# A change to a kernel

A Trainium2 kernel in Tile for eight cores. Each change is traced through the code before it is run; then its result is given, and at the end why.

## The inputs

From the reference program:

~~~python
kernel_name = 'mk_perceiver_d1_seqx_r2_d97167'
~~~

The reference program's inputs, by name, type and shape, before any split over the cores:

~~~text
x: bfloat16 [2, 512, 512]
ctx_1024: bfloat16 [2, 8192, 512]
L0_xattn_hW: bfloat16 [512, 512]
L0_xattn_hb: bfloat16 [512]
L0_xattn_cW: bfloat16 [512, 512]
L0_xattn_cb: bfloat16 [512]
L0_xattn_qW: bfloat16 [512, 512]
L0_xattn_qb: bfloat16 [512]
L0_xattn_kW: bfloat16 [512, 512]
L0_xattn_kb: bfloat16 [512]
L0_xattn_vW: bfloat16 [512, 512]
L0_xattn_vb: bfloat16 [512]
L0_xattn_oW: bfloat16 [512, 512]
L0_xattn_ob: bfloat16 [512]
L0_attn_A_log: bfloat16 [512, 16]
L0_attn_B_param: bfloat16 [512, 16]
L0_attn_C_param: bfloat16 [512, 16]
L0_attn_log_dt: bfloat16 [512]
L0_attn_in_w: bfloat16 [1024, 512]
L0_attn_in_b: bfloat16 [1024]
L0_attn_out_w: bfloat16 [512, 512]
L0_attn_out_b: bfloat16 [512]
L0_attn_ln_g: bfloat16 [512]
L0_attn_ln_b: bfloat16 [512]
L0_ffn_gate_w: bfloat16 [512, 8]
L0_ffn_gate_b: bfloat16 [8]
L0_ffn_expert_w: bfloat16 [8, 512, 512]
L0_ffn_expert_b: bfloat16 [8, 512]
~~~

## The kernel

This version passes the check below. Parts that the changes do not touch are left out, as marked.

~~~python
import math
import numpy as np
import ml_dtypes
from concourse import mybir, bass
from concourse.libnrt import PhysicalAddress, get_dma_mask_from_physical, logical_to_physical_core_id
from concourse.kernels.custom_comms.operand import DstId, remote_transfer
Pool = mybir.EngineType.Pool
BF = mybir.dt.bfloat16
F32 = mybir.dt.float32
U32 = mybir.dt.uint32
ACT = mybir.ActivationFunctionType
OP = mybir.AluOpType
AX = mybir.AxisListType
SCALE = 1.0 / math.sqrt(512.0)
EPS = 1e-5
NPBF = ml_dtypes.bfloat16
def input_shard_spec():
    tok = ("core_b", "hbm")
    every = ("core_a", "core_b", "hbm")
    return {
        "x": ("core_a", tok, None),
        "ctx_1024": ("core_a", tok, None),
        "L0_xattn_oW": (every, None),
        "L0_attn_in_w": (every, None),
        "L0_attn_out_w": (every, None),
        "L0_attn_A_log": (tok, None),
        "L0_attn_B_param": (tok, None),
        "L0_attn_C_param": (tok, None),
        "L0_attn_log_dt": (tok,),
    }
def _phys(arm, r):
    lg = arm.logical - arm.logical % 8 + r
    return logical_to_physical_core_id(lg % 128, arm.node_id_4, trn_type="TRN2")
def _lanes(arm, peers, per):
    ps = arm.pa.phys
    free = {r: get_dma_mask_from_physical(ps, _phys(arm, r)) for r in peers}
    taken, got = 0, {}
    for r in sorted(peers, key=lambda r: (bin(free[r]).count("1"), r)):
        m = [e for e in range(16) if (free[r] & ~taken) >> e & 1][:per]
        assert len(m) == per
        got[r] = sum(1 << e for e in m)
        taken |= got[r]
    return got
def _send(cc, arm, moves, per, sem):
    lanes = _lanes(arm, list(moves), per)
    out = []
    for r, (src, dst) in moves.items():
        pa = PhysicalAddress.from_phys(_phys(arm, r), node_id=arm.node_id_4)
        out.append(remote_transfer(
            dst_ids=[DstId(rid=pa.rid, pnc=pa.pnc)], dma_engine_mask=lanes[r],
            remote_sem=sem.sem, src=src, dst=dst))
    cc.remote_dma_fused(out)
# ... lines 53 to 65 left out
def kernel(tc, ins, outs):
    nc = tc.nc
    I = lambda n: ins[n]
    X = lambda n: ins["L0_xattn_" + n]
    S = lambda n: ins["L0_attn_" + n]
    Mo = lambda n: ins["L0_ffn_" + n]
    out = outs[0]
    V, A, G, PE, SP = nc.vector, nc.scalar, nc.gpsimd, nc.tensor, nc.sync
    SPE = mybir.EngineType.SP
# ... lines 75 to 83 left out
    with tc.sbuf_pool(name="sb", bufs=1) as sb, \
# ... lines 85 to 91 left out
        def t(shape, dt, name, tag=None):
            return sb.tile(shape, dt, name=name, tag=tag or name)
        def bank(pool, shape, dt, name, tag):
            return pool.tile(shape, dt, name=name, tag=tag)
        def after(dma, ins_name):
            tc.add_manual_dep(dma.ins, ins_name, mybir.DependencyInfo(
                mybir.DependencyClass.Sync, mybir.DependencyReason.DATA))
            return dma
        x_sb = t([128, 512], BF, "x_sb")
        idb = t([128, 128], BF, "idb")
        hq = t([128, 2, 4, 512], BF, "hq", "A8")
        kc = t([128, 2, 4, 512], BF, "kc", "B8")
        ctxN = t([128, 16, 512], BF, "ctxN")
        bv = t([8, 128], BF, "bv")
        bv2 = t([20, 128], BF, "bv2")
        cst = t([128, 276], F32, "cst_sb")
        idf = cst[:, 148:276]
        ssm = t([16, 3, 128], BF, "ssm")
        ldt = t([16, 8], BF, "ldt")
        def wload(eng, src, dst):
            return eng.dma_start(out=dst, in_=src.rearrange("(c p) i -> p c i", p=128))
        def bload(eng, src, lo, n):
            b = bv[lo:lo + n, :] if lo < 8 else bv2[lo - 8:lo - 8 + n, :]
            eng.dma_start(out=b, in_=src.rearrange("(c p) -> c p", p=128))
        SP.dma_start(out=x_sb[:], in_=I("x")[0])
        A.dma_start(out=idb[:], in_=idb_d[:, :])
        hview = X("hW").rearrange("(c p) i -> p c i", p=128)
        SP.dma_start(out=hq[:, 0, 0:2], in_=hview[:, 0:2])
        SP.dma_start(out=hq[:, 0, 2:4], in_=hview[:, 2:4])
        wload(SP, X("qW"), hq[:, 1])
        bload(A, X("hb"), 0, 4)
        bload(A, X("qb"), 4, 4)
        A.preload_act_table_set("natural_log_exp_and_others")
        wload(SP, X("kW"), kc[:, 0])
        wload(SP, X("cW"), kc[:, 1])
        cview = I("ctx_1024")[0].rearrange("(p k) d -> p k d", k=16)
        for c in range(4):
            SP.dma_start(out=ctxN[:, 4 * c:4 * c + 4, :], in_=cview[:, 4 * c:4 * c + 4, :])
        G.dma_start(out=ldt[:], in_=S("log_dt").rearrange("(g c) -> g c", g=16))
        for k, nme in enumerate(("A_log", "B_param", "C_param")):
            G.dma_start(out=ssm[:, k, :], in_=S(nme).rearrange("(g c) n -> g (c n)", g=16))
        bload(G, X("vb"), 8, 4)
        bload(G, S("ln_g"), 12, 4)
        bload(G, S("ln_b"), 16, 4)
        bload(G, S("in_b"), 20, 8)
        G.dma_start(out=cst[:], in_=cst_d[:, :])
        hW, qW, kW, cW = hq[:, 0], hq[:, 1], kc[:, 0], kc[:, 1]
        qg = t([128, 4, 4, 128], BF, "qg")
        wg = t([128, 8, 1280], BF, "wg")
        orx = t([128, 3, 516], mybir.dt.uint16, "orx")
        urx = t([128, 4, 128], BF, "urx")
        yrx = t([128, 4, 128], BF, "yrx")
        frx = [t([128, 8, 256], BF, "frx0"), t([128, 8, 256], BF, "frx1")]
        epsc = t([128, 2], F32, "epsc")
        V.memset(epsc[:, 0:1], EPS)
        V.memset(epsc[:, 1:2], EPS * EPS)
        zero = t([128, 512], BF, "zero", "sh9")
        V.memset(zero[:], 0.0)
        pz = bank(psA, [128, 512], F32, "ps_warm", "a")
        for _ in range(7):
            PE.matmul(pz[:], zero[:, 0:128], zero[:], start=True, stop=True)
        with tc.collective(replica_groups=[list(range(8))],
                           shared_outs=[qg[:], wg[:], orx[:], urx[:], yrx[:], frx[0][:], frx[1][:]], sems=7) as cc:
            sQ, sW, sO, sU, sY, sF, sG = cc.sems
            def stats(src, name):
                st = wk.tile([128, 6], F32, name=name + "_st", tag="st")
                V.bn_stats(st[:], src)
                mv = t([128, 2], F32, name + "_mv")
                V.bn_aggr(mv[:], st[:])
                return mv
            def stats2(src, name):
                st = wk.tile([128, 2, 6], F32, name=name + "_st", tag="st2")
                for h in range(2):
                    V.bn_stats(st[:, h], src[:, 256 * h:256 * h + 256])
                mv = t([128, 2], F32, name + "_mv")
                V.bn_aggr(mv[:], st[:])
                return mv
            def rsqrt(var, mul, add, name):
                a = wk.tile([128, 1], F32, name=name + "_a", tag="rsq")
                A.activation(a[:], var, ACT.Ln, scale=mul, bias=epsc[:, add:add + 1])
                r = t([128, 1], F32, name)
                A.activation(r[:], a[:], ACT.Exp, scale=-0.5)
                return r
            def center(dst, src, mv, r):
                return V.tensor_scalar(dst, src, mv[:, 0:1], r[:], OP.subtract, OP.mult)
            def transp(src_of, n, ident, name, width=128, pool="t"):
                ps = bank({"t": psT, "s": psS, "a": psA}[pool], [128, n, width], BF, name, pool)
                for k in range(n):
                    PE.transpose(ps[:, k, :], src_of(k), ident)
                return ps
# ... lines 182 to 191 left out
            v3 = lambda ap: ap.rearrange("g (c n) -> g c n", c=8)
            def ssm_a():
                dtb = dt[:].unsqueeze(2).to_broadcast([16, 8, 16])
                A.activation(dt[:], ldt[:], ACT.Exp)
                A.activation(lc[:, 0, :], ssm[:, 0, :], ACT.Exp)
                G.tensor_scalar(dt[:], dt[:], 1e-4, 1.0, OP.max, OP.min)
                G.tensor_tensor(v3(lc[:, 0, :]), v3(lc[:, 0, :]), dtb, OP.mult)
                G.tensor_scalar(lc[:, 0, :], lc[:, 0, :], -1.0, math.log(1e-8), OP.mult, OP.max)
                G.tensor_scalar(lc[:, 0, :], lc[:, 0, :], -1e-8, None, OP.min)
                G.tensor_tensor(lc[:, 1, :], ssm[:, 2, :], ssm[:, 1, :], OP.mult)
                G.tensor_tensor(v3(lc[:, 1, :]), v3(lc[:, 1, :]), dtb, OP.mult)
            lam8 = lambda h, n: lct[:, 0, 8 * h:8 * h + 8].unsqueeze(2).to_broadcast([128, 8, n])
            j8 = cst[:, 0:128].unsqueeze(1).to_broadcast([128, 8, 128])
            def ssm_a2():
                ps = bank(psT, [128, 2, 16], F32, "ps_lc", "t")
                for k in range(2):
                    PE.transpose(ps[:, k, :], lc[:, k, :], idf[:16, :16])
                A.copy(lct[:], ps[:])
            def ssm_b():
                lam = lct[:, 0, :]
                for h in range(2):
                    G.tensor_tensor(e1[:, 8 * h:8 * h + 8], j8, lam8(h, 128), OP.mult)
                G.tensor_tensor(e2[:], cst[:, 128:132].unsqueeze(1).to_broadcast([128, 16, 4]),
                                lam.unsqueeze(2).to_broadcast([128, 16, 4]), OP.mult)
            def ssm_b2():
                A.activation(e2[:], e2[:], ACT.Exp)
                G.tensor_tensor(e2[:], e2[:], lct[:, 1, :].unsqueeze(2).to_broadcast([128, 16, 4]), OP.mult)
                for c in range(8):
                    G.tensor_scalar(bd[:, :, c, :], e2[:], cst[:, 132 + c:133 + c], None, OP.mult)
                bdf = bd[:].rearrange("p g c i -> p g (c i)")
                G.tensor_copy(bdb[:, 0], bdf)
                G.tensor_tensor(bdb[:, 1], bdf, bdb[:, 0], OP.subtract)
            def ssm_c(h):
                A.activation(e1b[:, 8 * h:8 * h + 8], e1[:, 8 * h:8 * h + 8], ACT.Exp)
# ... lines 226 to 230 left out
            def wT(w, r, name, ks):
                for c in ks:
                    ps = transp(lambda k: w[:, c, 128 * k:128 * k + 128], 4, idb[:], name + "_ps", pool="s")
                    (V.tensor_copy if c % 2 else A.copy)(r[:, :, 128 * c:128 * c + 128], ps[:])
            def lin(lhs_of, rhs, name, pool="a"):
                r = [bank({"t": psT, "a": psA}[pool], [128, 2, 128], F32, name, pool) for _ in range(2)]
                for f, ks in ((0, (0, 1)), (2, (0, 1)), (0, (2, 3)), (1, range(4)), (2, (2, 3)), (3, range(4))):
                    for k in ks:
                        PE.matmul(r[f // 2][:, f % 2, :], lhs_of(k, f), rhs[:, k, :], start=(k == 0), stop=(k == 3))
                return r
            def evac(dst, ps, bias=None):
                for h in range(2):
                    if bias is None:
                        r = V.tensor_copy(dst[:, 2 * h:2 * h + 2], ps[h][:])
                    else:
                        r = V.tensor_tensor(dst[:, 2 * h:2 * h + 2], ps[h][:],
                                            bias[:, 2 * h:2 * h + 2].unsqueeze(2).to_broadcast([128, 2, 128]), OP.add)
                return r
            hWT = t([128, 4, 512], BF, "hWT", "b0")
            qWT = t([128, 4, 512], BF, "qWT", "b1")
            wT(hW, hWT, "hWT", range(2))
            ps = transp(lambda k: xn[:, 128 * k:128 * k + 128], 4, idb[:], "ps_xnT")
            xnT = t([128, 4, 128], BF, "xnT", "sh1")
            V.tensor_copy(xnT[:], ps[:])
            wT(hW, hWT, "hWT", range(2, 4))
            psb = bank(psT, [128, 8], BF, "ps_bv", "t")
            PE.transpose(psb[:], bv[0:8, :], idb[:8, :8])
            bcol = t([128, 28], F32, "bcol")
            V.tensor_copy(bcol[:, 0:8], psb[:])
            ps = lin(lambda k, f: hWT[:, k, 128 * f:128 * f + 128], xnT, "ps_h")
            hT = t([128, 4, 128], BF, "hT", "sh2")
            evac(hT, ps, bcol[:, 0:4])
            wT(qW, qWT, "qWT", range(4))
            ps = lin(lambda k, f: qWT[:, k, 128 * f:128 * f + 128], hT, "ps_q", "t")
            qT32 = t([128, 4, 128], F32, "qT32", "f2k")
            qT = t([128, 4, 128], BF, "qT", "sh3")
            evac(qT, ps, bcol[:, 4:8])
            for f in range(4):
                A.activation(qT32[:, f], ps[f // 2][:, f % 2], ACT.Identity, bias=bcol[:, 4 + f:5 + f])
            ssm_a()
            ps = lin(lambda k, f: kW[:, k, 128 * f:128 * f + 128], qT, "ps_t")
            tT = t([128, 4, 128], BF, "tT", "sh4")
            evac(tT, ps)
            ps = lin(lambda k, f: cW[:, k, 128 * f:128 * f + 128], tT, "ps_qp", "t")
            qpT = t([128, 4, 128], BF, "qpT")
            qp_done = evac(qpT, ps).ins.name
            def peer(me, d):
                return me - me % 4 + ((me % 4) ^ d)
            for arm in tc.SwitchCoreId([Pool], n=512):
                me = arm.logical % 8
                _send(cc, arm, {peer(me, d): (qpT[:], qg[:, d]) for d in (1, 2, 3)}, 4, sQ)
            cc.wait_inc(sQ, 12, acquire=[qg[:]])
            vW = t([128, 2, 4, 512], BF, "vW_sb", "k8")[:, 0]
            oWs = t([64, 512], BF, "oWs", "sh6")
            inWs = t([128, 512], BF, "inWs", "f2kb")
            outWs = t([64, 512], BF, "outWs", "sh8")
            after(SP.dma_start(out=oWs[:], in_=X("oW")[:, :]), qp_done)
            SP.dma_start(out=inWs[:], in_=S("in_w")[:, :])
            SP.dma_start(out=outWs[:], in_=S("out_w")[:, :])
            wload(SP, X("vW"), vW)
            def rowload(src, n, name):
                b = t([128, n], BF, name)
                SP.dma_start(out=b[:], in_=src.partition_broadcast(128))
                return b
            cb_bc = rowload(X("cb")[:], 512, "cb_bc")
            ob_bc = rowload(X("ob")[:], 512, "ob_bc")
            inbr = t([1, 512], BF, "inbr")
            SP.dma_start(out=inbr[:], in_=S("in_b")[0:512].unsqueeze(0))
            ones1 = t([1, 128], BF, "ones1")
            G.memset(ones1[:], 1.0)
            outb_bc = rowload(S("out_b")[:], 512, "outb_bc")
            gb_bc = rowload(Mo("gate_b")[:], 8, "gb_bc")
            def ssm_k():
                ps = bank(psS, [128, 16, 32], F32, "ps_k", "s")
                for g in range(16):
                    for h in range(2):
                        PE.matmul(ps[:, g, :], e1b[:, g, :], bdb[:, h, g, :], start=(h == 0), stop=(h == 1))
                kv = ps[:].rearrange("p g (c i) -> p i g c", i=4)
                for i in range(4):
                    A.copy(kt_sb[:, i, :].rearrange("p (g c) -> p g c", c=8), kv[:, i])
            def dft(src, h, name, pool="a"):
                ps = bank({"t": psT, "a": psA}[pool], [128, 2, 2, 128], F32, name, pool)
                for ri in range(2):
                    for f in range(2):
                        lo = 512 * ri + 256 * h + 128 * f
                        for i in range(4):
                            PE.matmul(ps[:, ri, f, :], fwd[:, i, lo:lo + 128], src[:, i, :], start=(i == 0), stop=(i == 3))
                return ps
            def ssm_f(h, kk, ps):
                A.copy(kk[:, h, 0], ps[:])
                A.copy(kk[:, h, 1, 0], ps[:, 1])
                A.copy(kk[:, h, 1, 1], ps[:, 0])
                if h == 0:
                    A.mul(kk[0:1, 0, 0, 1, 0, :], ps[0:1, 1, 0, :], 0.0)
                    A.mul(kk[0:1, 0, 1, 0, 0, :], ps[0:1, 1, 0, :], 0.0)
                    A.copy(kk[0:1, 0, 1, 1, 0, :], ps[0:1, 1, 0, :])
            gw_b = t([128, 4, 8], BF, "gw_b")
            SP.dma_start(out=gw_b[:], in_=Mo("gate_w").rearrange("(c p) e -> p c e", p=128))
            eb = t([8, 512], BF, "eb")
            SP.dma_start(out=eb[:], in_=Mo("expert_b")[:, :])
            ew = t([128, 8, 4, 512], BF, "ew")
            def eload(lo, hi, dep=None):
                for e in range(lo, hi):
                    d_ = SP.dma_start(out=ew[:, e], in_=Mo("expert_w")[e].rearrange("(c p) o -> p c o", p=128))
                    if dep:
                        after(d_, dep)
            eload(0, 1)
            ctxT = t([128, 4, 2048], BF, "ctxT")
            qsrc = lambda d: qpT[:] if d == 0 else qg[:, d]
            st = {}
            def ctx_k(kt, pool, eng):
                ps = transp(lambda d: ctxN[:, kt, 128 * d:128 * d + 128], 4, idb[:], "ps_ctxT", pool=pool)
                eng(ctxT[:, :, 128 * kt:128 * kt + 128], ps[:])
            def begin(d):
                st[d] = dict(mx=wk.tile([128, 4], F32, name=f"mx{d}", tag="mx"), sc=[],
                             o=t([128, 516 if d else 4], mybir.dt.uint16, f"o_sb{d}"))
            def score(d, c, pool="s"):
                ps = bank({"s": psS, "a": psA}[pool], [128, 512], F32, f"ps_s{d}", pool)
                for k in range(4):
                    PE.matmul(ps[:], qsrc(d)[:, k, :], ctxT[:, k, 512 * c:512 * c + 512], start=(k == 0), stop=(k == 3))
                st[d]["sm"] = V.tensor_reduce(st[d]["mx"][:, c:c + 1], ps[:], AX.X, OP.max).ins.name
                st[d]["sc"].append(ps)
            def soft(d):
                s = st[d]
                s["ml"] = ml = s["o"][:, -4:].bitcast(F32)
                nm = wk.tile([128, 1], F32, name=f"nm{d}", tag="nm")
                V.tensor_reduce(nm[:], s["mx"][:], AX.X, OP.max)
                s["nm"] = V.tensor_scalar(nm[:], nm[:], -SCALE, None, OP.mult).ins.name
                V.tensor_scalar(ml[:, 0:1], nm[:], -1.0, None, OP.mult)
                s["ls"] = wk.tile([128, 4], F32, name=f"ls{d}", tag="ls")
                s["p"] = t([128, 2048], BF, f"p_sb{d}", f"b{d % 2}")
                for c in range(4):
                    A.activation(s["p"][:, 512 * c:512 * c + 512], s["sc"][c][:], ACT.Exp, bias=nm[:], scale=SCALE,
                                 accum_out=s["ls"][:, c:c + 1])
            def ptrans(d):
                s = st[d]
                s["pt"] = t([128, 16, 128], BF, f"pt{d}", ("A8", "b4", "b5", "b4")[d])
                for h in range(2):
                    ps = bank(psT, [128, 8, 128], BF, "ps_pt", "t")
                    for k in range(8):
                        kk_ = 8 * h + k
                        PE.transpose(ps[:, k, :], s["p"][:, 128 * kk_:128 * kk_ + 128], idb[:])
                    (V.tensor_copy if h else A.copy)(s["pt"][:, 8 * h:8 * h + 8, :], ps[:])
                V.tensor_reduce(s["ml"][:, 1:2], s["ls"][:], AX.X, OP.add)
            def pv(d, ks=range(16)):
                s = st[d]
                if 0 in ks:
                    s["po"] = bank(psA, [128, 512], F32, "ps_o", "a")
                for k in ks:
                    PE.matmul(s["po"][:], s["pt"][:, k, :], ctxN[:, k, :], start=(k == 0), stop=(k == 15))
            def osend(d):
                s = st[d]
                s["oc"] = V.tensor_copy(s["o"][:, 0:512].bitcast(BF), s["po"][:]).ins.name
                for arm in tc.SwitchCoreId([Pool], n=512):
                    me = arm.logical % 8
                    _send(cc, arm, {peer(me, d): (s["o"][:], orx[:, d - 1])}, 8, sO)
            def warm(n):
                pz = bank(psA, [128, 512], F32, "ps_warm", "a")
                for _ in range(n):
                    PE.matmul(pz[:], idb[:], ctxN[:, 0, :], start=True, stop=True)
            ws = t([128, 1280], BF, "ws")
            g1 = t([128, 4, 64], BF, "g1", "sh7")
            id64 = idb[:64, :64]
            def wprep_o():
                ps = transp(lambda k: oWs[:, 128 * k:128 * k + 128], 4, id64, "ps_ow", width=64, pool="a")
                A.copy(ws[:, 768:1024], flat(ps[:]))
            def wprep_a():
                ps = transp(lambda k: inWs[:, 128 * k:128 * k + 128], 4, idb[:], "ps_inw")
                V.tensor_copy(ws[:, 0:512], flat(ps[:]))
                ps = transp(lambda k: outWs[:, 128 * k:128 * k + 128], 4, id64, "ps_outw", width=64)
                V.tensor_copy(ws[:, 512:768], flat(ps[:]))
            def wprep_b():
                oT = ws[:, 768:1024].rearrange("p (c f) -> p c f", c=4)
                ps = bank(psA, [128, 4, 64], F32, "ps_g1", "a")
                for c in range(4):
                    for f in range(4):
                        PE.matmul(ps[:, c, :], vW[:, f, 128 * c:128 * c + 128], oT[:, f, :], start=(f == 0), stop=(f == 3))
                V.tensor_copy(g1[:], ps[:])
            def wprep_c():
                ps = bank(psA, [128, 4, 64], F32, "ps_g2", "a")
                for d in range(4):
                    for c in range(4):
                        PE.matmul(ps[:, d, :], cW[:, c, 128 * d:128 * d + 128], g1[:, c, :], start=(c == 0), stop=(c == 3))
                w_done = V.tensor_copy(ws[:, 1024:1280], flat(ps[:])).ins.name
                cc.remote_dma_broadcast_einops(wg[:], ws[:], remote_sem=sW, repeat="R p f -> S p R f")
                return w_done
            uWT = lambda k, h: wg[:, 2 * h:2 * h + 2, 128 * k:128 * k + 128]
            zWT = lambda k, c: wg[:, 4 + c, 128 * k:128 * k + 128]
            outWT = lambda k: wg[:, :, 512 + 64 * k:512 + 64 * k + 64]
            oWT = lambda k: wg[:, :, 768 + 64 * k:768 + 64 * k + 64]
            voWT = lambda k: wg[:, :, 1024 + 64 * k:1024 + 64 * k + 64]
            vcb = t([128, 4], F32, "vcb")
            qvT = t([128, 4, 128], BF, "qvT", "sh5")
            xob = t([128, 512], F32, "xob")
            def qv_a():
                j = t([128, 4, 512], F32, "vcb_terms", "d8")
                for f in range(4):
                    G.tensor_tensor(j[:, f], vW[:, f, :], cb_bc[:], OP.mult)
                return j
            def qv_b(j):
                for f in range(4):
                    A.activation(j[:, f], j[:, f], ACT.Copy, accum_out=vcb[:, f:f + 1])
                G.tensor_tensor(vcb[:], vcb[:], bcol[:, 8:12], OP.add)
                G.tensor_tensor(qvT[:], qT32[:], bc4(vcb[:]), OP.add)
            ve = {0: A.copy, 1: V.tensor_copy}
            for kt in range(8):
                ctx_k(kt, "s", ve[kt % 2])
            begin(0)
            score(0, 0)
            for kt in range(8, 12):
                ctx_k(kt, "ta"[kt % 2], ve[kt % 2])
            score(0, 1)
            for kt in range(12, 16):
                ctx_k(kt, "ta"[kt % 2], ve[kt % 2])
            score(0, 2)
            ssm_a2()
            ssm_b()
            score(0, 3)
            wprep_o()
            soft(0)
            wprep_a()
            wprep_b()
            psb = bank(psT, [128, 20], BF, "ps_bv2", "t")
            PE.transpose(psb[:], bv2[:], idb[:20, :20])
            V.tensor_copy(bcol[:, 8:28], psb[:])
            begin(1)
            for c in range(4):
                score(1, c, "s" if c else "a")
            soft(1)
            ptrans(0)
            w_done = wprep_c()
            ssm_b2()
            begin(2)
            fwd = t([128, 4, 1024], BF, "fwd", "B8")
# ... lines 465 to 469 left out
            soft(2)
            eload(1, 4, st[2]["nm"])
            ssm_c(0)
            ssm_c(1)
# ... lines 474 to 477 left out
            for c in range(3):
                score(3, c)
            eload(4, 8, st[3]["sm"])
            ptrans(2)
            score(3, 3)
            pv(2, range(12))
            soft(3)
            ptrans(3)
            pv(2, range(12, 16))
            osend(2)
            pv(3)
            qv_b(vterms)
            osend(3)
            after(SP.dma_start(out=fwd[:], in_=fwd_d[:, :, :]), st[3]["oc"])
            cc.wait_inc(sW, 16, acquire=[wg[:]])
            pq = bank(psA, [128, 512], F32, "ps_qv", "a")
            for k in range(4):
                PE.matmul(pq[:], qvT[:, k, :], oWT(k), start=(k == 0), stop=False)
            xobq = xob
            cc.wait_inc(sO, 24, acquire=[orx[:]])
            s0 = st[0]
            po = [None] * 4
            oT0 = t([128, 4, 128], BF, "oT0", "sh2")
            def pvT(d):
                po[d] = bank(psS, [128, 128], F32, "ps_oT0", "s")
                for k in range(16):
                    PE.matmul(po[d][:], ctxN[:, k, 128 * d:128 * d + 128], s0["pt"][:, k, :], start=(k == 0), stop=(k == 15))
            def pvT_out(d):
                A.copy(oT0[:, d, :], po[d][:])
# ... lines 507 to 532 left out
            V.tensor_copy(oTm[:], ps[:])
            pw = bank(psT, [128, 512], F32, "ps_x1", "t")
            for k in range(4):
                PE.matmul(pw[:], oT0[:, k, :], voWT(k), start=(k == 0), stop=(k == 3))
            for k in range(4):
                PE.matmul(pq[:], oTm[:, k, :], voWT(k), start=False, stop=(k == 3))
            V.scalar_tensor_tensor(xobq[:], pw[:], wgt[:, 0:1], xobq[:], OP.mult, OP.add)
            x1 = t([128, 512], F32, "x1", "f2k")
            hs = [slice(0, 256), slice(256, 512)]
            for c in hs:
                V.tensor_tensor(x1[:, c], pq[:, c], xobq[:, c], OP.add)
            late = t([128, 4, 512], F32, "late", "d8")
            ssm_k()
            mv1 = stats2(x1, "ln1")
            s12 = rsqrt(mv1[:, 1:2], 1.0 + EPS, 1, "s12")
            kk = t([128, 2, 2, 2, 2, 128], F32, "kk", "k8")
            kf = [dft(kt_sb, 0, "ps_kf0")]
            n1 = t([128, 512], BF, "n1", "sh0")
            n1T = t([128, 4, 128], BF, "n1T", "sh1")
            for c in hs:
                center(n1[:, c], x1[:, c], mv1, s12)
            pn = [transp(lambda k: n1[:, 256 * h + 128 * k:256 * h + 128 * k + 128], 2, idb[:], "ps_n1") for h in range(2)]
            for k in (0, 2, 1, 3):
                g_, b_ = bcol[:, 12 + k:13 + k], bcol[:, 16 + k:17 + k]
                if k < 2:
                    V.tensor_scalar(n1T[:, k, :], pn[0][:, k, :], g_, b_, OP.mult, OP.add)
                else:
                    A.activation(n1T[:, k, :], pn[1][:, k - 2, :], ACT.Identity, scale=g_, bias=b_)
            s1 = rsqrt(mv1[:, 1:2], 1.0, 0, "s1")
            u = t([128, 4, 128], BF, "u", "sh4")
            pu = [bank(psS, [128, 2, 128], F32, "ps_u", "s") for h in range(2)]
            for h in range(2):
                PE.matmul(flat(pu[h][:]), ones1[:], inbr[:, 256 * h:256 * h + 256], start=True, stop=False)
            for k in range(4):
                for h in range(2):
                    PE.matmul(pu[h][:], n1T[:, k, :], uWT(k, h), start=False, stop=(k == 3))
            V.tensor_copy(u[:, 0:2], pu[0][:])
            A.copy(u[:, 2:4], pu[1][:])
            for arm in tc.SwitchCoreId([Pool], n=512):
                me = arm.logical % 8
                g = me - me % 4
                _send(cc, arm, {r: (u[:, r % 4, :], urx[:, me % 4]) for r in range(g, g + 4)}, 4, sU)
            cc.wait_inc(sU, 16, acquire=[urx[:]])
            psz = bank(psS, [128, 4, 128], F32, "ps_z", "s")
            for c in range(4):
                for k in range(4):
                    PE.matmul(psz[:, c, :], zWT(k, c), n1T[:, k, :], start=(k == 0), stop=(k == 3))
            kf.append(dft(kt_sb, 1, "ps_kf1", "t"))
            for h in range(2):
                ssm_f(h, kk, kf[h])
            z = late[:, 1].rearrange("p (c f) -> p c f", c=4)
            V.tensor_tensor(z, psz[:], bc4(bcol[:, 24:28]), OP.add)
            sg = late[:, 2].rearrange("p (c f) -> p c f", c=4)
            V.tensor_scalar(sg, z, -43.0, None, OP.max)
            r = late[:, 3]
            center(r[:], x1[:], mv1, s1)
            A.activation(sg, sg, ACT.Exp, scale=-1.0)
            A.activation(sg, sg, ACT.Ln, bias=1.0)
            A.activation(sg, sg, ACT.Exp, scale=-1.0)
            rb = t([128, 2, 512], BF, "rb")
            G.tensor_tensor(r[:], r[:], outb_bc[:], OP.add)
            G.tensor_copy(rb[:, 0], r[:])
            G.tensor_tensor(rb[:, 1], r[:], rb[:, 0], OP.subtract)
            zs = t([128, 4, 128], BF, "zs", "sh6")
            G.tensor_tensor(zs[:], z, sg, OP.mult)
            yf = t([128, 2, 2, 2, 128], BF, "yf", "e2k")
            psy = [bank(psS, [128, 2, 128], F32, "ps_y", "s") for h in range(2)]
            uf = [dft(urx, h, f"ps_uf{h}") for h in range(2)]
            pp = [[wk.tile([128, 2, 2, 128], BF, name=f"pp{i}{h}", tag=f"junk{i}") for h in range(2)] for i in range(2)]
            def prod(h, i):
                V.tensor_tensor(pp[i][h][:], uf[h][:], kk[:, h, i], OP.mult)
            def comb(h, i):
                V.tensor_tensor(yf[:, h, i], pp[i][h][:, 0], pp[i][h][:, 1], (OP.subtract, OP.add)[i])
                for q in range(2):
                    for f in range(2):
                        PE.matmul(flat(psy[q][:]), yf[:, h, i, f, :], inv[:, 4 * i + 2 * h + f, 256 * q:256 * q + 256],
                                  start=(h + i + f == 0), stop=(h + i + f == 3))
# ... lines 610 to 620 left out
            for arm in tc.SwitchCoreId([Pool], n=512):
                me = arm.logical % 8
                g = me - me % 4
                _send(cc, arm, {r_: (y[:, r_ % 4, :], yrx[:, me % 4]) for r_ in range(g, g + 4)}, 4, sY)
            cc.wait_inc(sY, 16, acquire=[yrx[:]])
            py = [bank(psS, [128, 256], F32, "ps_y2", "s") for h in range(2)]
            for h in range(2):
# ... lines 628 to 631 left out
            for h in range(2):
                V.tensor_tensor(yz[:, 2 * h:2 * h + 2], yrx[:, 2 * h:2 * h + 2], zs[:, 2 * h:2 * h + 2], OP.mult)
            for h in range(2):
                for k in range(4):
                    PE.matmul(py[h][:].rearrange("p (s f) -> p s f", s=4), yz[:, k, :], outWT(k)[:, 4 * h:4 * h + 4], start=False, stop=(k == 3))
            warm(9)
            x2 = late[:, 0]
            sm = t([128, 4], F32, "ln2_sum")
            for h in range(2):
                V.tensor_scalar(x2[:, hs[h]], py[h][:], 10.0, -10.0, OP.min, OP.max)
            for h in range(2):
                V.scalar_tensor_tensor(x2[:, hs[h]], x2[:, hs[h]], 1.0, x1[:, hs[h]], OP.mult, OP.add, accum_out=sm[:, h:h + 1])
            V.tensor_scalar(sm[:, 2:3], sm[:, 0:1], sm[:, 1:2], -1.0 / 512, OP.add, OP.mult)
            nh = t([128, 2, 512], BF, "nh", "d8b")
            for c in hs:
                V.tensor_scalar(nh[:, 0, c], x2[:, c], sm[:, 2:3], None, OP.add)
            sq = late[:, 3]
            A.activation(sq, x2, ACT.Square, bias=sm[:, 2:3], accum_out=sm[:, 3:4])
            lnv = t([128, 1], F32, "ln2_log")
            A.activation(lnv[:], sm[:, 3:4], ACT.Ln, scale=1.0 / 512, bias=epsc[:, 0:1])
            r2 = t([128, 1], F32, "r2")
            A.activation(r2[:], lnv[:], ACT.Exp, scale=-0.5)
            sd = t([128, 1], F32, "sd2")
            A.activation(sd[:], lnv[:], ACT.Exp, scale=0.5)
            n2b = t([128, 2, 4, 128], BF, "n2b", "n2b")
            for h in range(2):
                p_ = bank(psT, [128, 2, 128], BF, "ps_n2", "t")
                for k in range(2):
                    PE.transpose(p_[:, k, :], nh[:, 0, 256 * h + 128 * k:256 * h + 128 * k + 128], idb[:])
                V.tensor_copy(n2b[:, 0, 2 * h:2 * h + 2], p_[:])
            V.scalar_tensor_tensor(nh[:, 1], x2, sm[:, 2:3], nh[:, 0], OP.add, OP.subtract)
            fin = t([128, 512], BF, "fin", "sh9")
            px = {}
            def expert(e, ks=range(4)):
                if 0 in ks:
                    px[e] = bank(psS, [128, 512], F32, "ps_e", "s")
                for k in ks:
                    PE.matmul(px[e][:], n2b[:, 0, k, :], ew[:, e, k, :], start=(k == 0), stop=(k == 3))
            expert(0)
            p_ = transp(lambda k: nh[:, 1, 128 * k:128 * k + 128], 4, idb[:], "ps_n2l")
# ... lines 672 to 691 left out
            def acc(e, h):
                c = hs[h]
                V.scalar_tensor_tensor(x2[:, c], px[e][:, c], ohr[:, e:e + 1], x2[:, c], OP.mult, OP.add)
# ... lines 695 to 722 left out
            def finish(h):
                c = ho[h]
                V.scalar_tensor_tensor(fin[:, c], pf[h][:], r2[:], x2[:, c], OP.mult, OP.add)
            def ship(h, sem):
                for arm in tc.SwitchCoreId([Pool, SPE, mybir.EngineType.Activation], n=512):
                    me = arm.logical % 8
                    if me:
                        _send(cc, arm, {0: (fin[:, ho[h]], frx[h][:, me])}, 8, sem)
                    else:
                        cc.wait_inc(sem, 56, acquire=[frx[h][:]])
                        SP.dma_start(out=out[0, 0:128, ho[h]], in_=fin[:, ho[h]])
                        A.dma_start(out=out[0, 128:512, ho[h]].rearrange("(r p) f -> p r f", p=128), in_=frx[h][:, 1:4])
                        SP.dma_start(out=out[1, :, ho[h]].rearrange("(r p) f -> p r f", p=128), in_=frx[h][:, 4:8])
# ... lines 736 to 740 left out
~~~

## The check

Each version is built for the chip and then run in the instruction-level simulator with its race detector on. The run must end, and the outputs must be finite and agree with the reference within bounds. A version can fail by a data race, a semaphore race, a deadlock, NaN or inf, wrong values, a read of memory that it has not written, or a refusal by the build. The simulator fills memory that was never written with NaN and refuses most reads of bytes that still belong to an earlier tile. Tile gives a tile its slot at its first write; tiles of one tag take their slots in the order in which the code first writes them, while other ready work may be reordered; a deadlock over slots is found when the kernel is built. The race detector takes semaphore waits and drains, with what follows from them, as order. Queue order serves between TensorE's matmuls and transposes, except in the row-tile case below; on another engine it does not order a compute instruction's write after an earlier compute instruction's read, whatever the distance. It also counts as data races, when nothing orders them, two engines on one PSUM bank and 32-partition quadrant, reads included; two matmuls from different row tiles of one tiling mode into one bank and quadrant; and two Pool instructions in which different Q7 cores both read or both write the same 16 partitions, the cores being counted from each operand's start partition. A wait on an engine's compute instruction covers its earlier compute instructions. Most reads of SBUF or PSUM bytes last written under another tensor's name are refused, padding included.

## Change 1, to the kernel above

~~~diff
--- before.py
+++ after.py
@@ -22,6 +22,7 @@
         "ctx_1024": ("core_a", tok, None),
         "L0_xattn_oW": (every, None),
         "L0_attn_in_w": (every, None),
+        "L0_attn_in_b": (every,),
         "L0_attn_out_w": (every, None),
         "L0_attn_A_log": (tok, None),
         "L0_attn_B_param": (tok, None),
@@ -103,7 +104,7 @@
         kc = t([128, 2, 4, 512], BF, "kc", "B8")
         ctxN = t([128, 16, 512], BF, "ctxN")
         bv = t([8, 128], BF, "bv")
-        bv2 = t([20, 128], BF, "bv2")
+        bv2 = t([13, 128], BF, "bv2")
         cst = t([128, 276], F32, "cst_sb")
         idf = cst[:, 148:276]
         ssm = t([16, 3, 128], BF, "ssm")
@@ -122,10 +123,11 @@
         bload(A, X("hb"), 0, 4)
         bload(A, X("qb"), 4, 4)
         A.preload_act_table_set("natural_log_exp_and_others")
+        cview = I("ctx_1024")[0].rearrange("(p k) d -> p k d", k=16)
+        SP.dma_start(out=ctxN[:, 0:4, :], in_=cview[:, 0:4, :])
         wload(SP, X("kW"), kc[:, 0])
         wload(SP, X("cW"), kc[:, 1])
-        cview = I("ctx_1024")[0].rearrange("(p k) d -> p k d", k=16)
-        for c in range(4):
+        for c in range(1, 4):
             SP.dma_start(out=ctxN[:, 4 * c:4 * c + 4, :], in_=cview[:, 4 * c:4 * c + 4, :])
         G.dma_start(out=ldt[:], in_=S("log_dt").rearrange("(g c) -> g c", g=16))
         for k, nme in enumerate(("A_log", "B_param", "C_param")):
@@ -133,18 +135,20 @@
         bload(G, X("vb"), 8, 4)
         bload(G, S("ln_g"), 12, 4)
         bload(G, S("ln_b"), 16, 4)
-        bload(G, S("in_b"), 20, 8)
+        bload(G, S("in_b"), 20, 1)
         G.dma_start(out=cst[:], in_=cst_d[:, :])
         hW, qW, kW, cW = hq[:, 0], hq[:, 1], kc[:, 0], kc[:, 1]
         qg = t([128, 4, 4, 128], BF, "qg")
-        wg = t([128, 8, 1280], BF, "wg")
+        wg = t([128, 8, 1282], BF, "wg")
         orx = t([128, 3, 516], mybir.dt.uint16, "orx")
         urx = t([128, 4, 128], BF, "urx")
         yrx = t([128, 4, 128], BF, "yrx")
         frx = [t([128, 8, 256], BF, "frx0"), t([128, 8, 256], BF, "frx1")]
-        epsc = t([128, 2], F32, "epsc")
+        epsc = t([128, 4], F32, "epsc")
         V.memset(epsc[:, 0:1], EPS)
-        V.memset(epsc[:, 1:2], EPS * EPS)
+        V.memset(epsc[:, 1:2], EPS - EPS * EPS / (1.0 + EPS))
+        V.memset(epsc[:, 2:3], -0.5 * math.log1p(EPS))
+        V.memset(epsc[:, 3:4], 10.0)
         zero = t([128, 512], BF, "zero", "sh9")
         V.memset(zero[:], 0.0)
         pz = bank(psA, [128, 512], F32, "ps_warm", "a")
@@ -246,6 +250,10 @@
                         r = V.tensor_tensor(dst[:, 2 * h:2 * h + 2], ps[h][:],
                                             bias[:, 2 * h:2 * h + 2].unsqueeze(2).to_broadcast([128, 2, 128]), OP.add)
                 return r
+            ctxT = t([128, 4, 2048], BF, "ctxT")
+            def ctx_k(kt, pool, eng):
+                ps = transp(lambda d: ctxN[:, kt, 128 * d:128 * d + 128], 4, idb[:], "ps_ctxT", pool=pool)
+                eng(ctxT[:, :, 128 * kt:128 * kt + 128], ps[:])
             hWT = t([128, 4, 512], BF, "hWT", "b0")
             qWT = t([128, 4, 512], BF, "qWT", "b1")
             wT(hW, hWT, "hWT", range(2))
@@ -255,22 +263,26 @@
             wT(hW, hWT, "hWT", range(2, 4))
             psb = bank(psT, [128, 8], BF, "ps_bv", "t")
             PE.transpose(psb[:], bv[0:8, :], idb[:8, :8])
-            bcol = t([128, 28], F32, "bcol")
+            bcol = t([128, 21], F32, "bcol")
+            lnb = t([128, 4], BF, "lnb")
             V.tensor_copy(bcol[:, 0:8], psb[:])
             ps = lin(lambda k, f: hWT[:, k, 128 * f:128 * f + 128], xnT, "ps_h")
             hT = t([128, 4, 128], BF, "hT", "sh2")
             evac(hT, ps, bcol[:, 0:4])
             wT(qW, qWT, "qWT", range(4))
+            ctx_k(0, "s", A.copy)
             ps = lin(lambda k, f: qWT[:, k, 128 * f:128 * f + 128], hT, "ps_q", "t")
             qT32 = t([128, 4, 128], F32, "qT32", "f2k")
             qT = t([128, 4, 128], BF, "qT", "sh3")
             evac(qT, ps, bcol[:, 4:8])
             for f in range(4):
                 A.activation(qT32[:, f], ps[f // 2][:, f % 2], ACT.Identity, bias=bcol[:, 4 + f:5 + f])
-            ssm_a()
+            ctx_k(1, "s", A.copy)
             ps = lin(lambda k, f: kW[:, k, 128 * f:128 * f + 128], qT, "ps_t")
             tT = t([128, 4, 128], BF, "tT", "sh4")
             evac(tT, ps)
+            ctx_k(2, "s", A.copy)
+            ssm_a()
             ps = lin(lambda k, f: cW[:, k, 128 * f:128 * f + 128], tT, "ps_qp", "t")
             qpT = t([128, 4, 128], BF, "qpT")
             qp_done = evac(qpT, ps).ins.name
@@ -294,10 +306,8 @@
                 return b
             cb_bc = rowload(X("cb")[:], 512, "cb_bc")
             ob_bc = rowload(X("ob")[:], 512, "ob_bc")
-            inbr = t([1, 512], BF, "inbr")
-            SP.dma_start(out=inbr[:], in_=S("in_b")[0:512].unsqueeze(0))
-            ones1 = t([1, 128], BF, "ones1")
-            G.memset(ones1[:], 1.0)
+            ones = t([128, 128], BF, "ones")
+            G.memset(ones[:], 1.0)
             outb_bc = rowload(S("out_b")[:], 512, "outb_bc")
             gb_bc = rowload(Mo("gate_b")[:], 8, "gb_bc")
             def ssm_k():
@@ -335,12 +345,8 @@
                     if dep:
                         after(d_, dep)
             eload(0, 1)
-            ctxT = t([128, 4, 2048], BF, "ctxT")
             qsrc = lambda d: qpT[:] if d == 0 else qg[:, d]
             st = {}
-            def ctx_k(kt, pool, eng):
-                ps = transp(lambda d: ctxN[:, kt, 128 * d:128 * d + 128], 4, idb[:], "ps_ctxT", pool=pool)
-                eng(ctxT[:, :, 128 * kt:128 * kt + 128], ps[:])
             def begin(d):
                 st[d] = dict(mx=wk.tile([128, 4], F32, name=f"mx{d}", tag="mx"), sc=[],
                              o=t([128, 516 if d else 4], mybir.dt.uint16, f"o_sb{d}"))
@@ -388,7 +394,8 @@
                 pz = bank(psA, [128, 512], F32, "ps_warm", "a")
                 for _ in range(n):
                     PE.matmul(pz[:], idb[:], ctxN[:, 0, :], start=True, stop=True)
-            ws = t([128, 1280], BF, "ws")
+            ws = t([128, 1282], BF, "ws")
+            wraw = t([128, 4, 128], BF, "wraw", "sh3")
             g1 = t([128, 4, 64], BF, "g1", "sh7")
             id64 = idb[:64, :64]
             def wprep_o():
@@ -396,7 +403,8 @@
                 A.copy(ws[:, 768:1024], flat(ps[:]))
             def wprep_a():
                 ps = transp(lambda k: inWs[:, 128 * k:128 * k + 128], 4, idb[:], "ps_inw")
-                V.tensor_copy(ws[:, 0:512], flat(ps[:]))
+                A.copy(wraw[:], ps[:])
+                V.tensor_tensor(ws[:, 0:512].rearrange("p (c f) -> p c f", c=4), ps[:], bc4(bcol[:, 12:16]), OP.mult)
                 ps = transp(lambda k: outWs[:, 128 * k:128 * k + 128], 4, id64, "ps_outw", width=64)
                 V.tensor_copy(ws[:, 512:768], flat(ps[:]))
             def wprep_b():
@@ -406,14 +414,17 @@
                     for f in range(4):
                         PE.matmul(ps[:, c, :], vW[:, f, 128 * c:128 * c + 128], oT[:, f, :], start=(f == 0), stop=(f == 3))
                 V.tensor_copy(g1[:], ps[:])
+                ps = bank(psT, [128, 1], F32, "ps_wb", "t")
+                for k in range(4):
+                    PE.matmul(ps[:], wraw[:, k, :], lnb[:, k:k + 1], start=(k == 0), stop=(k == 3))
+                V.tensor_tensor(ws[:, 1280:1282].bitcast(F32), ps[:], bcol[:, 20:21], OP.add)
             def wprep_c():
                 ps = bank(psA, [128, 4, 64], F32, "ps_g2", "a")
                 for d in range(4):
                     for c in range(4):
                         PE.matmul(ps[:, d, :], cW[:, c, 128 * d:128 * d + 128], g1[:, c, :], start=(c == 0), stop=(c == 3))
-                w_done = V.tensor_copy(ws[:, 1024:1280], flat(ps[:])).ins.name
+                V.tensor_copy(ws[:, 1024:1280], flat(ps[:]))
                 cc.remote_dma_broadcast_einops(wg[:], ws[:], remote_sem=sW, repeat="R p f -> S p R f")
-                return w_done
             uWT = lambda k, h: wg[:, 2 * h:2 * h + 2, 128 * k:128 * k + 128]
             zWT = lambda k, c: wg[:, 4 + c, 128 * k:128 * k + 128]
             outWT = lambda k: wg[:, :, 512 + 64 * k:512 + 64 * k + 64]
@@ -433,7 +444,7 @@
                 G.tensor_tensor(vcb[:], vcb[:], bcol[:, 8:12], OP.add)
                 G.tensor_tensor(qvT[:], qT32[:], bc4(vcb[:]), OP.add)
             ve = {0: A.copy, 1: V.tensor_copy}
-            for kt in range(8):
+            for kt in range(3, 8):
                 ctx_k(kt, "s", ve[kt % 2])
             begin(0)
             score(0, 0)
@@ -443,6 +454,10 @@
             for kt in range(12, 16):
                 ctx_k(kt, "ta"[kt % 2], ve[kt % 2])
             score(0, 2)
+            psb = bank(psT, [128, 13], BF, "ps_bv2", "t")
+            PE.transpose(psb[:], bv2[:], idb[:13, :13])
+            A.copy(bcol[:, 8:21], psb[:])
+            A.copy(lnb[:], psb[:, 8:12])
             ssm_a2()
             ssm_b()
             score(0, 3)
@@ -450,15 +465,12 @@
             soft(0)
             wprep_a()
             wprep_b()
-            psb = bank(psT, [128, 20], BF, "ps_bv2", "t")
-            PE.transpose(psb[:], bv2[:], idb[:20, :20])
-            V.tensor_copy(bcol[:, 8:28], psb[:])
             begin(1)
             for c in range(4):
                 score(1, c, "s" if c else "a")
             soft(1)
             ptrans(0)
-            w_done = wprep_c()
+            wprep_c()
             ssm_b2()
             begin(2)
             fwd = t([128, 4, 1024], BF, "fwd", "B8")
@@ -485,11 +497,18 @@
             ptrans(3)
             pv(2, range(12, 16))
             osend(2)
+            cc.wait_inc(sW, 16, acquire=[wg[:]])
+            wbias = lambda r: wg[:, r, 1280:1282].bitcast(F32)
+            dgu = t([128, 4, 2, 128], BF, "dgu", "e2k")
+            for r in range(4):
+                V.tensor_scalar(dgu[:, r, 0], idb[:], wbias(r), None, OP.mult)
+                V.scalar_tensor_tensor(dgu[:, r, 1], idb[:], wbias(r), dgu[:, r, 0], OP.mult, OP.subtract)
+            zb = t([128, 4], F32, "zb")
+            V.tensor_copy(zb[:].unsqueeze(2), wg[:, 4:8, 1280:1282].bitcast(F32))
             pv(3)
             qv_b(vterms)
             osend(3)
             after(SP.dma_start(out=fwd[:], in_=fwd_d[:, :, :]), st[3]["oc"])
-            cc.wait_inc(sW, 16, acquire=[wg[:]])
             pq = bank(psA, [128, 512], F32, "ps_qv", "a")
             for k in range(4):
                 PE.matmul(pq[:], qvT[:, k, :], oWT(k), start=(k == 0), stop=False)
@@ -539,35 +558,41 @@
             V.scalar_tensor_tensor(xobq[:], pw[:], wgt[:, 0:1], xobq[:], OP.mult, OP.add)
             x1 = t([128, 512], F32, "x1", "f2k")
             hs = [slice(0, 256), slice(256, 512)]
-            for c in hs:
-                V.tensor_tensor(x1[:, c], pq[:, c], xobq[:, c], OP.add)
             late = t([128, 4, 512], F32, "late", "d8")
+            ls = t([128, 8], F32, "ln1_s")
+            for h in range(2):
+                V.scalar_tensor_tensor(x1[:, hs[h]], pq[:, hs[h]], 1.0, xobq[:, hs[h]], OP.mult, OP.add, accum_out=ls[:, h:h + 1])
+                A.activation(late[:, 1, hs[h]], x1[:, hs[h]], ACT.Square, accum_out=ls[:, 2 + h:3 + h])
             ssm_k()
-            mv1 = stats2(x1, "ln1")
-            s12 = rsqrt(mv1[:, 1:2], 1.0 + EPS, 1, "s12")
-            kk = t([128, 2, 2, 2, 2, 128], F32, "kk", "k8")
-            kf = [dft(kt_sb, 0, "ps_kf0")]
+            ub = t([128, 512], F32, "ub")
+            pb = bank(psS, [128, 512], F32, "ps_ub", "s")
+            for r in range(4):
+                for i in range(2):
+                    PE.matmul(pb[:, 128 * r:128 * r + 128], ones[:], dgu[:, r, i], start=(i == 0), stop=(i == 1))
+            nm = ls[:, 4:5]
+            V.tensor_scalar(nm, ls[:, 0:1], ls[:, 1:2], -1.0 / 512, OP.add, OP.mult)
             n1 = t([128, 512], BF, "n1", "sh0")
             n1T = t([128, 4, 128], BF, "n1T", "sh1")
             for c in hs:
-                center(n1[:, c], x1[:, c], mv1, s12)
+                V.tensor_scalar(n1[:, c], x1[:, c], nm, None, OP.add)
+            e2c = EPS * EPS / (1.0 + EPS)
+            V.tensor_scalar(ls[:, 5:6], ls[:, 0:1], ls[:, 1:2], 1.0 / 512, OP.add, OP.mult)
+            V.tensor_scalar(ls[:, 6:7], ls[:, 2:3], 1.0 / 512, e2c, OP.mult, OP.add)
+            V.scalar_tensor_tensor(ls[:, 6:7], nm, ls[:, 5:6], ls[:, 6:7], OP.mult, OP.add)
+            s12 = t([128, 1], F32, "s12")
+            A.activation(ls[:, 7:8], ls[:, 3:4], ACT.Ln, scale=1.0 / 512, bias=ls[:, 6:7])
+            A.activation(s12[:], ls[:, 7:8], ACT.Exp, scale=-0.5, bias=epsc[:, 2:3])
             pn = [transp(lambda k: n1[:, 256 * h + 128 * k:256 * h + 128 * k + 128], 2, idb[:], "ps_n1") for h in range(2)]
-            for k in (0, 2, 1, 3):
-                g_, b_ = bcol[:, 12 + k:13 + k], bcol[:, 16 + k:17 + k]
-                if k < 2:
-                    V.tensor_scalar(n1T[:, k, :], pn[0][:, k, :], g_, b_, OP.mult, OP.add)
-                else:
-                    A.activation(n1T[:, k, :], pn[1][:, k - 2, :], ACT.Identity, scale=g_, bias=b_)
-            s1 = rsqrt(mv1[:, 1:2], 1.0, 0, "s1")
+            V.tensor_copy(n1T[:, 0:2], pn[0][:])
+            A.copy(n1T[:, 2:4], pn[1][:])
+            A.copy(ub[:], pb[:])
             u = t([128, 4, 128], BF, "u", "sh4")
             pu = [bank(psS, [128, 2, 128], F32, "ps_u", "s") for h in range(2)]
             for h in range(2):
-                PE.matmul(flat(pu[h][:]), ones1[:], inbr[:, 256 * h:256 * h + 256], start=True, stop=False)
-            for k in range(4):
-                for h in range(2):
-                    PE.matmul(pu[h][:], n1T[:, k, :], uWT(k, h), start=False, stop=(k == 3))
-            V.tensor_copy(u[:, 0:2], pu[0][:])
-            A.copy(u[:, 2:4], pu[1][:])
+                for k in range(4):
+                    PE.matmul(pu[h][:], n1T[:, k, :], uWT(k, h), start=(k == 0), stop=(k == 3))
+                V.scalar_tensor_tensor(u[:, 2 * h:2 * h + 2].rearrange("p c f -> p (c f)"), flat(pu[h][:]), s12[:], ub[:, hs[h]], OP.mult, OP.add)
+            kk = t([128, 2, 2, 2, 2, 128], F32, "kk", "k8")
             for arm in tc.SwitchCoreId([Pool], n=512):
                 me = arm.logical % 8
                 g = me - me % 4
@@ -577,15 +602,30 @@
             for c in range(4):
                 for k in range(4):
                     PE.matmul(psz[:, c, :], zWT(k, c), n1T[:, k, :], start=(k == 0), stop=(k == 3))
-            kf.append(dft(kt_sb, 1, "ps_kf1", "t"))
-            for h in range(2):
-                ssm_f(h, kk, kf[h])
+            dgs = t([128, 2, 128], BF, "dgs")
+            V.tensor_scalar(dgs[:, 0], idb[:], s12[:], None, OP.mult)
+            V.scalar_tensor_tensor(dgs[:, 1], idb[:], s12[:], dgs[:, 0], OP.mult, OP.subtract)
+            p12 = bank(psT, [128, 128], F32, "ps_s12", "t")
+            for i in range(2):
+                PE.matmul(p12[:], ones[:], dgs[:, i], start=(i == 0), stop=(i == 1))
+            s12b = t([128, 128], F32, "s12b")
+            A.copy(s12b[:], p12[:])
+            kf = [dft(kt_sb, 0, "ps_kf0"), dft(kt_sb, 1, "ps_kf1", "t")]
             z = late[:, 1].rearrange("p (c f) -> p c f", c=4)
-            V.tensor_tensor(z, psz[:], bc4(bcol[:, 24:28]), OP.add)
+            V.tensor_tensor(z, psz[:], s12b[:].unsqueeze(1).to_broadcast([128, 4, 128]), OP.mult)
+            V.tensor_tensor(z, z, bc4(zb[:]), OP.add)
             sg = late[:, 2].rearrange("p (c f) -> p c f", c=4)
             V.tensor_scalar(sg, z, -43.0, None, OP.max)
+            var = t([128, 1], F32, "ln1_var")
+            V.tensor_scalar(var[:], ls[:, 3:4], 1.0 / 512, ls[:, 6:7], OP.mult, OP.add)
+            s1 = t([128, 1], F32, "s1")
+            A.activation(var[:], var[:], ACT.Ln, bias=epsc[:, 1:2])
+            A.activation(s1[:], var[:], ACT.Exp, scale=-0.5)
+            for h in range(2):
+                ssm_f(h, kk, kf[h])
             r = late[:, 3]
-            center(r[:], x1[:], mv1, s1)
+            V.tensor_scalar(r[:], x1[:], nm, s1[:], OP.add, OP.mult)
+            G.tensor_scalar(x1[:], x1[:], -10.0, None, OP.add)
             A.activation(sg, sg, ACT.Exp, scale=-1.0)
             A.activation(sg, sg, ACT.Ln, bias=1.0)
             A.activation(sg, sg, ACT.Exp, scale=-1.0)
@@ -638,13 +678,18 @@
             x2 = late[:, 0]
             sm = t([128, 4], F32, "ln2_sum")
             for h in range(2):
-                V.tensor_scalar(x2[:, hs[h]], py[h][:], 10.0, -10.0, OP.min, OP.max)
-            for h in range(2):
-                V.scalar_tensor_tensor(x2[:, hs[h]], x2[:, hs[h]], 1.0, x1[:, hs[h]], OP.mult, OP.add, accum_out=sm[:, h:h + 1])
+                A.activation(x2[:, hs[h]], py[h][:], ACT.Relu, bias=epsc[:, 3:4])
+                V.scalar_tensor_tensor(x2[:, hs[h]], x2[:, hs[h]], 20.0, x1[:, hs[h]], OP.min, OP.add, accum_out=sm[:, h:h + 1])
             V.tensor_scalar(sm[:, 2:3], sm[:, 0:1], sm[:, 1:2], -1.0 / 512, OP.add, OP.mult)
             nh = t([128, 2, 512], BF, "nh", "d8b")
-            for c in hs:
-                V.tensor_scalar(nh[:, 0, c], x2[:, c], sm[:, 2:3], None, OP.add)
+            V.tensor_scalar(nh[:, 0, hs[0]], x2[:, hs[0]], sm[:, 2:3], None, OP.add)
+            A.activation(nh[:, 0, hs[1]], x2[:, hs[1]], ACT.Identity, bias=sm[:, 2:3])
+            n2b = t([128, 2, 4, 128], BF, "n2b", "n2b")
+            for h in range(2):
+                p_ = bank(psT, [128, 2, 128], BF, "ps_n2", "t")
+                for k in range(2):
+                    PE.transpose(p_[:, k, :], nh[:, 0, 256 * h + 128 * k:256 * h + 128 * k + 128], idb[:])
+                (V.tensor_copy, A.copy)[h](n2b[:, 0, 2 * h:2 * h + 2], p_[:])
             sq = late[:, 3]
             A.activation(sq, x2, ACT.Square, bias=sm[:, 2:3], accum_out=sm[:, 3:4])
             lnv = t([128, 1], F32, "ln2_log")
@@ -653,12 +698,6 @@
             A.activation(r2[:], lnv[:], ACT.Exp, scale=-0.5)
             sd = t([128, 1], F32, "sd2")
             A.activation(sd[:], lnv[:], ACT.Exp, scale=0.5)
-            n2b = t([128, 2, 4, 128], BF, "n2b", "n2b")
-            for h in range(2):
-                p_ = bank(psT, [128, 2, 128], BF, "ps_n2", "t")
-                for k in range(2):
-                    PE.transpose(p_[:, k, :], nh[:, 0, 256 * h + 128 * k:256 * h + 128 * k + 128], idb[:])
-                V.tensor_copy(n2b[:, 0, 2 * h:2 * h + 2], p_[:])
             V.scalar_tensor_tensor(nh[:, 1], x2, sm[:, 2:3], nh[:, 0], OP.add, OP.subtract)
             fin = t([128, 512], BF, "fin", "sh9")
             px = {}
~~~

### Trace

1. The hunks, in diff order.
 - Inputs: `in_b` is sharded over all eight cores.
 - `bv2` goes from 20 to 13 rows.
 - The first `ctxN` load moves ahead of kW and cW.
 - The `in_b` load becomes one row. `wg` rows go from 1280 to 1282. `epsc` goes from 2 to 4 columns.
 - `ctxT`/`ctx_k` are defined earlier, and tiles 0, 1, 2 are transposed early through tag "s". `bcol` has 21 columns, and `lnb` is new.
 - `inbr`/`ones1` go, and `ones` [128,128] comes.
 - `ws` is 1282 wide, `wraw` takes tag "sh3", gamma is folded in, and `ps_wb` on "t" fills `ws[:, 1280:1282]`.
 - `w_done` goes, and the `bv2` transpose moves ahead of `wprep_a`.
 - The `sW` wait moves before `pv(3)`. `dgu` (tag "e2k") and `zb` are new.
 - LN1 is rewritten with `ls`, `pb`, `ub`. Then come `dgs`, `p12`, `s12b`, the z path, `s1`, and `x1 - 10` on Pool.
 - The x2 clip is split between ScalarE and VectorE, and the `n2b` block moves up.

2. Bias rows. `bload(G, S("in_b"), 20, 1)` gives `bv2[12:13]`, and the shard holds 1024/8 = 128 elements, so `(c p) -> c p` has c = 1. Rows 0-3 are vb, 4-7 ln_g, 8-11 ln_b, 12 in_b. After the transpose, `bcol[:, 8:21]` holds vb at 8-11, ln_g at 12-15, ln_b at 16-19, in_b at 20. `lnb` takes `psb[:, 8:12]`, which is ln_b. All 13 rows are loaded.

3. Does the 13-column bf16 transpose spoil anything? The Trainium skill's PSUM page says a transpose writes 2-byte slots in pairs and an odd count zeroes the half-word after the last element. That is slot 13, past the tile's last element 12, in the tile's own bank. Nothing reads it. The base is aligned and unit step, so elements 0-12 land in place. Closed by the reads `psb[:]` and `psb[:, 8:12]`.

4. Is `bcol[:, 12:16]` written before `wprep_a`? The copy now sits after `score(0, 2)`, and `wprep_a` follows `soft(0)`. The `vcb` read of columns 8-11 is later still. Yes.

5. `wprep_a`. ScalarE copies `ps` to `wraw` while VectorE multiplies the same bank into `ws[:, 0:512]`. Two engines read one bank; Tile serializes same-bank accesses of one tensor, so no collision. VectorE has one PSUM input and one SBUF input, which is legal. `wraw` follows `qT` in "sh3"; `qT`'s printed last use is the kW product, well before. Both are 1 KiB per partition.

6. `ps_wb`: lhsT `wraw[:, k, :]` is [d, f], rhs `lnb[:, k:k+1]` is [d, 1], k = 0..3 with start only at 0. The result at f is the sum over d of W[f,d] b[d]. Adding `bcol[:, 20:21]` gives the folded bias. `ws[:, 1280:1282].bitcast(F32)` starts at byte 2560, a multiple of 4.

7. Broadcast coverage. Written parts of `ws`: 0:512, 512:768, 768:1024, 1024:1280, 1280:1282. All 1282 columns are written before `remote_dma_broadcast_einops`. On arrival a rank's row is 2564 bytes, 641 words, so `wg[:, r, 1280:1282]` is 4-byte aligned for r = 0, 3 and 7 alike.

8. Can the earlier `sW` wait hang? Each core sends in `wprep_c` before reaching this wait, and `sW` still gets the same 16 increments. A core's broadcast needs no data from `osend(3)`, which now follows the wait. No cycle between cores follows. The `acquire=[wg[:]]` precedes `dgu`, `zb` and the old readers.

9. `dgu` for r = 0: part 0 is idb × bias rounded to bf16, part 1 is the remainder. `pb[:, 0:128]` = onesᵀ(hi + lo), so column j holds bias j on every partition. For r = 3 it is columns 384:512. Does the start at r = 1 damage r = 0? The start clears bits, not data, and group r = 0 is finished. Closed by the inner loop over i.

10. `dgu` shares "e2k" with `yf` and perhaps with tiles declared in lines 182 to 191, which are left out; no verdict is built on them. `dgu` is 2048 bytes, as is `yf`, and its last read (`pb`) precedes `yf`'s first write.

11. `late[:, 1]` is now first written by Square, earlier than before. The printed predecessor on "d8" is the `vcb_terms` tile, whose last readers are in `qv_b`, before this. The later `z` overwrites the square results, which nothing reads except through `accum_out`. Columns of `ls`: 0,1 sums; 2,3 squares; 4 minus mean; 5 mean; 6 partial; 7 log. Each is written before it is read.

12. Arithmetic. Column 6 becomes Q0/512 + e2c - mean²; adding Q1/512 gives var + EPS²/(1+EPS). Ln, then Exp with scale -0.5 and bias -0.5·log1p(EPS), gives rsqrt(var(1+EPS) + EPS²), the old `s12`. For `s1`, the bias EPS - EPS²/(1+EPS) brings var + EPS. Both agree with the old formulas.

13. u: `n1T` is the transpose of centred x1. `pu[h]` has tokens on partitions, so the per-partition `s12` is right, and `ub[:, hs[h]]` adds the folded bias. One PSUM tensor input. z: `psz` has features on partitions and tokens on the free dimension; `s12b` from `ones` and the `dgs` pair is s12 per token, and `zb` is per feature and rank 4+c. Both match.

14. PSUM slots. Tag "s" runs ps_k, pb, pu0, pu1, then psz; ps_k is drained by the kt copies and pb by the `ub` copy. On "t", p12 follows `pn`, both emptied by the `n1T` copies, and `ps_kf1` follows. On "a", kf0 comes after `pq`, which x1 has read, and `ssm_f` frees it before both `uf` tiles. Nothing here waits on its own successor.

15. `kk` still follows `vW` in "k8", with its first write in `ssm_f` after `wprep_b` and `qv_a` are done. `ones` is written by the Pool memset before `pb`.

16. Clip. Relu(py + 10), min 20, plus (x1 - 10) equals clip(py, -10, 10) + x1. Is x1 lowered before `r` reads it? The Pool write stands after `r`'s read in code, and Tile orders the pair. It is a SBUF operand on Pool, legal. The accumulated sum is of the new x2, as before. `n2b` moves up after both halves of `nh[:, 0]`, its only inputs.

17. Removed names. `mv1`, `inbr`, `ones1` have no printed reader left. `w_done` has none either; lines 465 to 469 are left out. Growth is `ub` 2 KiB plus about 1 KiB of `s12b`/`dgs`, against 1 KiB of `inbr`; the total cannot be formed.

18. Numerics. Gamma is folded into bf16 weights, which moves one rounding from activations to weights; the biases are carried as two bf16 parts. The error stays at bf16 scale. Variance as E[x²] - mean² is taken in fp32.

19. Weighing: no fault follows from the printed lines. The riskiest new access is the early read of `wg[:, r, 1280:1282]`, closed by `cc.wait_inc(sW, 16, acquire=[wg[:]])` before it and by the `ps_wb` write before the broadcast. The remaining doubt lies in the slots of "e2k". A pass is forecast.

Verdict before the run: it passes the check (chance of passing: 77 in 100).

### Result

The version produced NaN or inf.

~~~text
concourse.bass_interp.WorkerFailure: Worker process crashed during simulation: 4 (exit code 1)
Worker 4 raised bass_rust.NonfiniteError: ws_904 has 1 nan elements, 0.000609399375975039%
~~~

## Trying a fix

Worker 4 reports one NaN in `ws_904`. The percentage gives 1 / 0.00000609399 = 164096 = 128 × 1282 elements, so `ws` is counted as bf16, with the two new columns. `V.tensor_tensor(ws[:, 1280:1282].bitcast(F32), ...)` stores one fp32 bias across two bf16 elements. Its low half is arbitrary mantissa bits. Read as bf16 they form a NaN when the eight exponent bits are ones and the fraction is nonzero: 254 of 65536 patterns, some four among 8 × 128 biases. An unwritten column would hold 128 NaNs. The likely reader is the broadcast of `ws[:]`. Both elements must be ordinary bf16 numbers, so a high part and a remainder are sent and added on arrival in fp32. `o_sb` and `orx` carry their fp32 bits as uint16, so they need no mending.

~~~diff
--- before.py
+++ after.py
@@ -418,5 +418,6 @@
                 for k in range(4):
                     PE.matmul(ps[:], wraw[:, k, :], lnb[:, k:k + 1], start=(k == 0), stop=(k == 3))
-                V.tensor_tensor(ws[:, 1280:1282].bitcast(F32), ps[:], bcol[:, 20:21], OP.add)
+                V.tensor_tensor(ws[:, 1280:1281], ps[:], bcol[:, 20:21], OP.add)
+                V.scalar_tensor_tensor(ws[:, 1281:1282], ps[:], bcol[:, 20:21], ws[:, 1280:1281], OP.add, OP.subtract)
             def wprep_c():
                 ps = bank(psA, [128, 4, 64], F32, "ps_g2", "a")
@@ -499,11 +500,11 @@
             osend(2)
             cc.wait_inc(sW, 16, acquire=[wg[:]])
-            wbias = lambda r: wg[:, r, 1280:1282].bitcast(F32)
+            zb = t([128, 8], F32, "zb")
+            V.tensor_tensor(zb[:].unsqueeze(2), wg[:, :, 1280:1281], wg[:, :, 1281:1282], OP.add)
+            wbias = lambda r: zb[:, r:r + 1]
             dgu = t([128, 4, 2, 128], BF, "dgu", "e2k")
             for r in range(4):
                 V.tensor_scalar(dgu[:, r, 0], idb[:], wbias(r), None, OP.mult)
                 V.scalar_tensor_tensor(dgu[:, r, 1], idb[:], wbias(r), dgu[:, r, 0], OP.mult, OP.subtract)
-            zb = t([128, 4], F32, "zb")
-            V.tensor_copy(zb[:].unsqueeze(2), wg[:, 4:8, 1280:1282].bitcast(F32))
             pv(3)
             qv_b(vterms)
@@ -614,5 +615,5 @@
             z = late[:, 1].rearrange("p (c f) -> p c f", c=4)
             V.tensor_tensor(z, psz[:], s12b[:].unsqueeze(1).to_broadcast([128, 4, 128]), OP.mult)
-            V.tensor_tensor(z, z, bc4(zb[:]), OP.add)
+            V.tensor_tensor(z, z, bc4(zb[:, 4:8]), OP.add)
             sg = late[:, 2].rearrange("p (c f) -> p c f", c=4)
             V.tensor_scalar(sg, z, -43.0, None, OP.max)
~~~

Both sent elements are now rounded finite values, and their sum keeps about 16 bits of the bias, as precise as the split that `dgu` makes anyway. `zb` grows by 16 bytes per partition, and the counts on `sW` and the 1282 columns stay. The remainder's instruction has one PSUM input and the form already used for `nh[:, 1]`. The build ended before, so slots closed; a race or wrong value later in the rewritten norm, not reached yet, is the main risk. Chance of passing: 84 in 100.

The patched version passed the check.

The pass confirms that two rounded bf16 elements, added on arrival, carry the bias without the NaN. It only quiets the check: the bytes sent before were already the right fp32 biases, and the patch changes their format, adding no wait and leaving the broadcast count alone. Given up is precision: `zb` held the fp32 sum exactly and now keeps about 16 bits. No single hunk was run alone, and the patched version was not run on a chip. No other printed line stores fp32 through a bitcast into a bf16 tile.

## Why change 1 failed

The deciding rule is that the simulator scanned `ws` for finiteness as bf16, although an fp32 view wrote the last two columns; the element count in the message shows it. The declared dtype of `ws` and the dtype of the view `ws[:]` that the broadcast reads are both bf16, so the message does not tell which of the two the scan goes by. Before the change `ws` held only bf16 values, so no element was a fragment of a wider word.

On a chip only the checker objects: the broadcast moves bytes and the old readers bitcast back to the same finite fp32 (not run).

The trace in hindsight. Step 6 looked straight at the line and closed it on alignment: "starts at byte 2560, a multiple of 4". Step 7 repeated that for `wg`: "4-byte aligned for r = 0, 3 and 7 alike". Neither asked what the bytes mean under the declared type, assuming a bitcast view is harmless once aligned and fully written.

The printed code showed the contrast in `orx = t([128, 3, 516], mybir.dt.uint16, "orx")` and in `o_sb`, whose last columns carry fp32. The widened `ws` and `wg` are BF. With a scan at bf16, counting the fp32 low halves over all cores against the share of NaN patterns would have made a failure close to certain.

Step 18 is also wrong in saying that the biases are carried as two bf16 parts. In the failing version they travel as one fp32 word, and `zb` takes them as fp32; only `dgu` splits them. In the patched version they do travel as two parts. Step 19 is wrong in turn: it says that no fault follows from the printed lines and leaves the remaining doubt to the slots of "e2k", while the fault was in the store into `ws` that it cites as closing the riskiest read.

To carry over. When a change stores fp32 through a bitcast into a bf16 tile, check which dtype the simulator scans that tile at: low mantissa halves can read as NaN, which a uint16 declaration or a bf16 value-and-remainder pair avoids.
